# A change to a kernel

A Trainium2 kernel in raw Bass. Each change is traced through the code before it is run; then its result is given, and at the end why.

## The inputs

From the reference program:

~~~python
kernel_name = 'mk_conv_preact_d2_conv_nhwc256_r4_9e721c'
~~~

The reference program's inputs, by name, type and shape:

~~~text
x: float32 [8, 32, 32, 64]
L0_conv_wg: float32 [3, 3, 64]
L0_conv_wg1: float32 [3, 3, 64]
L0_conv_g_gamma: float32 [64]
L0_conv_g_beta: float32 [64]
L0_conv_g_mean: float32 [64]
L0_conv_g_var: float32 [64]
L0_conv_g1_gamma: float32 [64]
L0_conv_g1_beta: float32 [64]
L0_conv_g1_mean: float32 [64]
L0_conv_g1_var: float32 [64]
L0_conv_out_gamma: float32 [64]
L0_conv_out_beta: float32 [64]
L0_conv_out_mean: float32 [64]
L0_conv_out_var: float32 [64]
L1_conv_w_offset: float32 [3, 3, 64, 27]
L1_conv_b_offset: float32 [27]
L1_conv_filt: float32 [64, 64, 3, 3]
~~~

## The kernel

This version passes the check below. Parts that the changes do not touch are left out, as marked.

~~~python
import concourse.bass as bass
from concourse import mybir
from contextlib import ExitStack
import numpy as np
B, H, W, C = 8, 32, 32, 64
P = 128
UNITS = B
SIDES = P // H
WS = W // SIDES
WC = WS * C
GROUP_SIZE = 2
GROUPS = C // GROUP_SIZE
K2 = 9
OFFS = 3 * K2
DT, BN_EPS, GN_EPS = 0.2, 0.001, 1e-05
STEPS = 5
NDIR = 5
# ... lines 18 to 23 left out
PAIRS = WS // 2
# ... lines 25 to 32 left out
RING = 4
# ... lines 34 to 39 left out
C_MASK = len(NAMES) * P
C_BASE = C_MASK + C
C_ALL = C_BASE + WS * 2 * K2
CONST_PARTS = ((0, PLACE["diff"]), (PLACE["diff"], PLACE["smooth"]), (PLACE["smooth"], PLACE["minus"]),
               (PLACE["minus"], C_MASK), (C_MASK, C_ALL))
EYE, DIFF, SMOOTH, SHIFTS, PLACES = range(len(CONST_PARTS))
# ... lines 46 to 55 left out
OWN, TO_RIGHT, TO_BELOW, TO_LEFT, TO_ABOVE = range(NDIR)
TURNED_COEF = {"O": OWN, "R": TO_LEFT, "U": TO_BELOW, "L": TO_RIGHT, "B": TO_ABOVE, "C": NDIR, "F": NDIR + 1}
AT_Y = 3 * C + 2 * WC + H
AT_RIGHT, AT_BELOW = (C, AT_Y), (AT_Y, C)
AT_LEFT, AT_ABOVE = (2 * C + WC, AT_Y + WC), (AT_Y + WC, 2 * C + WC)
AT_OWN = AT_Y + 2 * WC + H
# ... lines 62 to 103 stand in the diff
copy1@15 tC+3 copy0@16 copy1@16 copy0@17 relu+3 copy1@17 copy0@18 copy1@18 squares2+3 squares1+4 root2+3
copy0@19 haloc+3 copy1@19 main2+3 root1+4 main1+4 sig+3 cb0+4 gxs+4 copy0@20 gys+4 copy1@20 log+4 gate0+4 cb1+4
exp+4 copy0@21 dcopy+4 c0+4 copy1@21 gate1+4 pcopy+4 copy0@22 edgec+4 copy1@22 tR+4 copy0@23 tL+4 tU+4 tB+4 tO+4
tF+4 copy1@23 tC+4 copy0@24 copy1@24 copy0@25 relu+4 copy1@25 copy0@26 copy1@26 squares2+4 squares1+5 root2+4
copy0@27 haloc+4 copy1@27 main2+4 root1+5 main1+5 sig+4 cb0+5 gxs+5 copy0@28 gys+5 copy1@28 log+5 gate0+5 cb1+5
exp+5 copy0@29 dcopy+5 c0+5 copy1@29 gate1+5 pcopy+5 copy0@30 edgec+5 copy1@30 tR+5 copy0@31 tL+5 tU+5 tB+5 tO+5
tF+5 copy1@31 tC+5 copy0@32 copy1@32 copy0@33 relu+5 copy1@33 copy0@34 copy1@34 squares2+5 squares1+6 root2+5
copy0@35 haloc+5 copy1@35 main2+5 root1+6 main1+6 sig+5 cb0+6 gxs+6 copy0@36 gys+6 copy1@36 log+6 gate0+6 cb1+6
exp+6 copy0@37 dcopy+6 c0+6 copy1@37 gate1+6 pcopy+6 copy0@38 edgec+6 copy1@38 tR+6 copy0@39 tL+6 tU+6 tB+6 tO+6
tF+6 copy1@39 tC+6 copy0@40 copy1@40 copy0@41 relu+6 copy1@41 copy0@42 copy1@42 squares2+6 squares1+7 root2+6
copy0@43 haloc+6 copy1@43 main2+6 root1+7 main1+7 sig+6 cb0+7 gxs+7 copy0@44 gys+7 copy1@44 log+7 gate0+7 cb1+7
exp+7 copy0@45 dcopy+7 c0+7 copy1@45 gate1+7 pcopy+7 copy0@46 edgec+7 copy1@46 tR+7 copy0@47 tL+7 tU+7 tB+7 tO+7
tF+7 copy1@47 tC+7 copy0@48 copy1@48 copy0@49 relu+7 copy1@49 copy0@50 copy1@50 squares2+7 root2+7 copy0@51
haloc+7 copy1@51 main2+7 sig+7 copy0@52 copy1@52 copy0@53 copy1@53 copy0@54 copy1@54 copy0@55 copy1@55 copy0@56
# ... lines 118 to 127 stand in the diff
conv0b+2 conv0+2 filt@4 flip0@5 conv1a+2 conv1b+2 flip1@5 conv1+2 filt@5 flip0@6 edge+2 own+2 flip1@6 fR+2
filt@6 flip0@7 stx0+2 sty0+2 fL+2 fU+2 sto0+2 fB+2 stx1+2 fO+2 sty1+2 fF+2 flip1@7 sto1+2 fC+2 filt@7 flip0@8
stx2+2 sty2+2 sto2+2 flip1@8 stx3+2 sty3+2 filt@8 sto3+2 sum1+3 flip0@9 stx4+2 sty4+2 sto4+2 flip1@9 back+2
filt@9 flip0@10 sum2+2 flip1@10 filt@10 sq2+2 flip0@11 sq1+3 halo+2 flip1@11 turn2+2 filt@11 off+2 turn+3 gx+3
init+3 row+2 flip0@12 gy+3 conv0a+3 flip1@12 conv0b+3 conv0+3 filt@12 flip0@13 conv1a+3 conv1b+3 flip1@13
conv1+3 filt@13 flip0@14 edge+3 own+3 flip1@14 fR+3 filt@14 flip0@15 stx0+3 sty0+3 fL+3 fU+3 sto0+3 fB+3 stx1+3
fO+3 sty1+3 fF+3 flip1@15 sto1+3 fC+3 filt@15 flip0@16 stx2+3 sty2+3 sto2+3 flip1@16 stx3+3 sty3+3 filt@16
sto3+3 sum1+4 flip0@17 stx4+3 sty4+3 sto4+3 flip1@17 back+3 filt@17 flip0@18 sum2+3 flip1@18 filt@18 sq2+3
# ... lines 136 to 161 left out
FILLS = {"sum1": [("sum1", 0, "dve", "mean1")],
# ... lines 163 to 166 left out
         "conv0": [("conv0", 5, "act", "gate0")],
         "conv1": [("conv1", 5, "act", "gate1")],
         "own": [("own", 1, "dve", "coef0")],
         "edge": [("edge", 5, "act", "edgec")],
         "fR": [("tR", 5, "act", "tR")],
         "fL": [("tL", 5, "act", "tL")],
         "fF": [("tF", 5, "act", "tF")],
         "fC": [("tC", 5, "act", "tC")],
# ... lines 175 to 181 stand in the diff
         "off": [("off", 3, "act", "sig")],
         "row": [("row", 2, "dve", "rowc")]}
FIRST_FILLS = {"turn": [("main1", 5, "act", "main1"), ("edges1", 6, "dve", "edges1")],
# ... lines 185 to 191 stand in the diff
PLAN = [(u,) + fill for name, u in PE_ORDER
        for fill in (u == 0 and FIRST_FILLS.get(name) or FILLS.get(name, []))]
AT = {fill[:2]: n for n, fill in enumerate(PLAN)}
EMPTIED = {}
for engine, order in (("act", ACT_ORDER), ("dve", DVE_ORDER)):
    when = {piece: n for n, piece in enumerate(order)}
    mine = sorted((when[f[4], f[0]], n) for n, f in enumerate(PLAN) if f[3] == engine)
    for count, (_, n) in enumerate(mine):
        EMPTIED[PLAN[n][:2]] = (engine, count + 1)
def build_program(nc, x_in, taps_in, offw_in, filt_in, offb_in, const_in, out_dram):
    f32, u32 = mybir.dt.float32, mybir.dt.uint32
    ALU, ACT, AX = mybir.AluOpType, mybir.ActivationFunctionType, mybir.AxisListType
    table = nc.dram_tensor("table", [ENTRIES, ENTRY], f32, kind="Internal").ap()
    table_y = table.rearrange("(b y x) e -> b y x e", b=B, y=TY)
    with ExitStack() as ctx:
        def sb(name, shape, dt=f32):
            return ctx.enter_context(nc.sbuf_tensor(name, shape, dt))
        def sem(name):
            return ctx.enter_context(nc.semaphore(name))
# ... lines 211 to 213 left out
        same_c = const[:, C_MASK:C_MASK + C]
# ... lines 215 to 217 left out
        ones = sb("ones", [P, P])
# ... lines 219 to 227 left out
        x1 = [x_ring[u % RING] for u in range(UNITS)]
        xc2 = sb("xc2", [P, WC])
        squares2 = sb("squares2", [P, WC])
        xn = sb("xn", [P, WC])
# ... lines 232 to 238 left out
        xc, squares = (p_arr, xc2), (r_arr, squares2)
        y_T = squares2[:, :]
        d_arr = sb("d_arr", [P, WC])
        c0 = sb("c0", [P, WC])
        force = sb("force", [P, WC])
        edge = sb("edge", [P, 2 * C])
        sum_x, dif_x = c0[:, 0:WC - 2 * C], force[:, 0:WC - 2 * C]
        coef = sb("coef", [P, NDIR, WC])
# ... lines 247 to 253 stand in the diff
        scalars = sb("scalars", [P, 4])
        one, b_const, log_const, minus_one = (scalars[:, i:i + 1] for i in range(4))
        unused = sb("unused", [P, UNUSED])
        pos = sb("pos", [P, WS * 2 * K2])
        low = sb("low", [P, WS * 2 * K2])
# ... lines 259 to 265 left out
        own_0, own_x = pixels[:, 0, 0:2, :], pixels[:, 1, 0:2, :]
# ... lines 267 to 270 left out
        banks = ctx.enter_context(nc.psum_tensor("banks", [P, 8, WC], f32))
# ... lines 272 to 278 left out
        s_const = [sem(f"const_in{i}") for i in range(len(CONST_PARTS))]
        s_taps, s_offw, s_filt, s_offb = (
            sem(n) for n in ("taps_in", "offw_in", "filt_in", "offb_in"))
        s_x = [sem(f"x_in{u}") for u in range(UNITS)]
        s_ones = sem("ones_set")
# ... lines 284 to 293 left out
        s_preset_bank = sem("bank_written_once")
# ... lines 295 to 298 left out
        s_full = sem("bank_full")
        s_act = sem("bank_emptied_by_act")
        s_dve = sem("bank_emptied_by_dve")
        s_rows = [[sem(f"row_{what}{i}_ready") for i in (1, 2)] for what in ("sums", "squares")]
        s_square = [sem(f"squares{i}_ready") for i in (1, 2)]
        s_sd = [sem(f"sd{i}_ready") for i in (1, 2)]
        s_xn = sem("xn_ready")
# ... lines 306 to 313 left out
        s_edge_rows = sem("moved_edge_rows_ready")
        s_d = sem("d_copied")
        s_c0 = sem("c0_ready")
        s_edge = sem("edge_ready")
        s_coef = sem("coefficients_ready")
# ... lines 319 to 325 stand in the diff
        s_prod = sem("products_ready")
        s_h = sem("h_ready")
        s_y = sem("y_scaled")
        s_back = sem("y_turned_back")
        s_layer = sem("layer_added")
# ... lines 331 to 351 left out
        def bank(u, what):
            return banks[:, PLAN[AT[u, what]][2], :]
        def full(u, what):
            return AT[u, what] + 1
        def emptied(u, what):
            engine, count = EMPTIED[u, what]
            return {"act": s_act, "dve": s_dve}[engine], count
        def turned_free(engine, u, what):
            if u:
                engine.wait_ge(s_full, full(u - 1, {"1": "conv1", "2": "off"}[what[-1]]))
# ... lines 362 to 369 left out
        def source(m):
            return banks[:, (3, 2)[m % 2], :]
# ... lines 372 to 375 left out
        EDGE = slice(H, 2 * P - H)
        EDGE_T = slice(LEFT * P + H, (RIGHT + 1) * P - H)
# ... lines 378 to 383 left out
        def load_side(engine, u, i):
            engine.dma_start(x1[u][i * H:(i + 1) * H, :],
                             x_in[u * H:(u + 1) * H, i * WC:(i + 1) * WC]).then_inc(s_x[u], 16)
        def store_sides(engine, u, first, cols, sides):
            for s in sides:
                at = s * WC + first * C
                engine.dma_start(out_dram[u * H:(u + 1) * H, at:at + cols * C],
                                 x1[u][s * H:(s + 1) * H, first * C:(first + cols) * C]).then_inc(s_store, 16)
# ... lines 392 to 401 left out
        def _(sp):
            def load_const(i):
                a, b = CONST_PARTS[i]
                sp.dma_start(const[:, a:b], const_in[:, a:b]).then_inc(s_const[i], 16)
# ... lines 406 to 428 left out
            def write_table(u):
                sp.wait_ge(*emptied(u, "halo"))
# ... lines 431 to 434 left out
            def fetch_far(u, first, last):
                if first == 0:
                    sp.wait_ge(s_table, 16 * TABLE_DMAS * (u + 1))
                    sp.wait_ge(*emptied(u, "row"))
# ... lines 439 to 450 left out
            for u in range(UNITS):
# ... lines 452 to 454 left out
                for g in range(GROUPS_U):
# ... lines 456 to 460 left out
                    if g == 0 and RING <= u + RING - 1 < UNITS:
                        sp.wait_ge(s_store, 16 * SIDES * (u * GROUPS_U + 1))
# ... lines 463 to 466 left out
            sp.wait_ge(s_store, 16 * SIDES * (UNITS * GROUPS_U + 1))
# ... lines 468 to 475 left out
        own_0 = own_0.rearrange("p a (w c) -> p (a w) c", c=C)
        own_x = own_x.rearrange("p a (w c) -> p (a w) c", c=C)
        @block.gpsimd
        def _(pool):
            def first_own_sums():
                gx, gy = wc(gates[:, 0, :]), wc(gates[:, 1, :])
                pool.wait_ge(*emptied(0, "conv0"))
                pool.tensor_tensor(own_x[:, 1:WS - 1, :], gx[:, 2:WS, :], gx[:, 0:WS - 2, :], ALU.subtract).then_inc(s_pool_own, 1)
                pool.wait_ge(*emptied(0, "conv1"))
                pool.tensor_tensor(own_0[:, :, 1:C - 1], gy[:, :, 2:C], gy[:, :, 0:C - 2], ALU.subtract).then_inc(s_pool_own, 1)
                pool.tensor_tensor(own_0[:, :, 0:1], gy[:, :, 1:2], gy[:, :, C - 1:C], ALU.subtract).then_inc(s_pool_own, 1)
# ... lines 487 to 492 stand in the diff
            ins.then_inc(s_scalars, 1)
            pool.memset(xT[:, :, :, :].rearrange("p i d n -> p (i d n)"), 0.0)
            pool.memset(xn2[:, 0, :], 0.0)
            for at in (0, C + WC, 2 * C + 2 * WC):
# ... lines 497 to 513 left out
                        ).then_inc(arrived(col, k), 16)
        @block.vector
        def _(dve):
            steps = [0]
            def seq(ins):
# ... lines 519 to 539 stand in the diff
            def variance(u, which):
                dve.wait_ge(s_full, full(u, f"sq{which}"))
                dve.tensor_scalar(gve[which - 1][:, :], bank(u, f"sq{which}")[:, 0:GROUPS], GN_EPS, None, ALU.add)\
                   .then_inc(s_dve, 1)
            def scale(u, which, dst):
                i = which - 1
# ... lines 546 to 552 left out
            def set_constants():
                dve.memset(ones[:, :], 1.0 / (H * W * GROUP_SIZE)).then_inc(s_ones, 1)
# ... lines 555 to 574 left out
            def gate_shifts():
                dve.wait_ge(s_const[PLACES], 16)
# ... lines 577 to 579 left out
            def conv_weights():
                dve.wait_ge(s_const[PLACES], 16)
# ... lines 582 to 586 left out
            def differences():
                dve.wait_ge(s_xn, 1)
                dve.tensor_tensor(sum_x, xn[:, 2 * C:], xn[:, 0:WC - 2 * C], ALU.add).then_inc(s_dif, 1)
                dve.tensor_tensor(dif_x, xn[:, 2 * C:], xn[:, 0:WC - 2 * C], ALU.subtract).then_inc(s_dif, 1)
            def turned_edges(u, what):
                dve.wait_ge(s_full, full(u, what))
# ... lines 593 to 595 left out
                for dh in ROW_ORDER:
                    ins = dve.tensor_copy(*shifted_rows(rows(xT[:, int(what[-1]) - 1, dh, EDGE_T]), rows(bank(u, what)[:, EDGE]), dh))
                    ins.then_inc(s_dve if dh == ROW_ORDER[-1] else s_edge_rows, 1)
# ... lines 599 to 608 left out
            def force_term(u):
                dve.wait_ge(s_d, u + 1)
                if u:
                    dve.wait_ge(s_h, u * STEPS)
                else:
                    dve.wait_ge(s_full, full(u, "gx"))
                dve.tensor_tensor(force[:, :], dp, xn[:, :], ALU.mult).then_inc(s_force, 1)
            def gate_term(u, i):
                dve.wait_ge(*emptied(u, f"conv{i}"))
                dve.wait_ge(s_d, u + 1)
# ... lines 619 to 639 left out
                dve.tensor_tensor(below[:, :, C - 1:C], q[:, :, 0:1], dy[:, :, 0:1], ALU.subtract)
                dve.tensor_tensor(up[:, :, 1:C], q[:, :, 0:C - 1], dy[:, :, 0:C - 1], ALU.add)
                dve.tensor_tensor(up[:, :, 0:1], q[:, :, C - 1:C], dy[:, :, C - 1:C], ALU.add).then_inc(s_coef, 1)
            def own_coefficient(u):
                dve.wait_ge(s_full, full(u, "own"))
# ... lines 645 to 658 stand in the diff
                dve.wait_ge(s_full, full(u, "own"))
                dve.wait_ge(s_d, u + 1)
                if u:
                    dve.wait_ge(s_h, STEPS * u)
                else:
                    first_rims()
                dve.scalar_tensor_tensor(own_prod, own_of(u), 6.0, d_arr[:, :], ALU.add, ALU.mult).then_inc(s_first, 1)
# ... lines 666 to 677 left out
            def seed(u, m):
                n = u * STEPS + m
                dve.wait_ge(s_c0, u + 1)
                if m % 2 == 0:
                    dve.wait_ge(*emptied(u, "tC"))
                dve.wait_ge(s_prod, 5 * n)
                if u == 0:
                    dve.tensor_tensor(target(m), (c0[:, :], c0_T)[1 - m % 2], target(m), ALU.mult).then_inc(s_seeded, 1)
                    return
                if m % 2 == 0:
                    dve.wait_ge(*emptied(u, "tF"))
                seq(dve.tensor_tensor(target(m), (c0[:, :], c0_T)[1 - m % 2], target(m), ALU.mult))
                dve.tensor_tensor(target(m), (force[:, :], force_T)[1 - m % 2], target(m), ALU.add).then_inc(s_seeded, 1)
            def products_x(u, m):
# ... lines 692 to 694 left out
                else:
                    dve.wait_ge(s_init, u + 1)
                    dve.wait_ge(s_edge, u + 1)
                    dve.wait_ge(*emptied(u, "edge"))
                    if u == 0:
                        dve.wait_ge(s_setup, 1)
                if m % 2:
                    for what in "RL":
                        dve.wait_ge(*emptied(u, "t" + what))
# ... lines 704 to 706 left out
                ins = dve.tensor_tensor(prod[:, right:right + WC], k[:, TO_RIGHT * WC:(TO_RIGHT + 1) * WC], h, ALU.mult)
                if odd:
                    first, far = P - H, WC - 2 * P + H
                    ins = dve.tensor_tensor(both(right - H, left + WC - right + H, [1, H]),
                                            two_of(k, TO_RIGHT * WC + first, gap + far, [1, H]), two_of(h, first, far, [1, H]),
                                            ALU.mult)
                ins.then_inc(s_prod, 1)
            def products_y(u, m):
# ... lines 715 to 718 left out
                if odd:
                    for what in "UB":
                        dve.wait_ge(*emptied(u, "t" + what))
# ... lines 722 to 730 left out
            def own_product(u, m):
                h = source(m)
                if m == 0:
                    dve.wait_ge(s_init, u + 1)
# ... lines 735 to 737 left out
                if m % 2:
                    dve.wait_ge(*emptied(u, "tO"))
                dve.tensor_tensor(own_prod, coefficients(m)[:, 0:WC], h, ALU.mult).then_inc(s_prod, 1)
            def final_add(u):
                dve.wait_ge(s_back, u + 1)
                dve.tensor_tensor(x1[u][:, :], banks[:, 3, :], x1[u][:, :], ALU.add).then_inc(s_layer, 1)
# ... lines 744 to 748 left out
            def positions(u, what, first, last):
# ... lines 750 to 754 left out
                else:
                    done = u + 2 if u else 1
                    if u == 0:
                        dve.wait_ge(s_const[PLACES], 16)
                    else:
                        dve.wait_ge(s_corners, u)
                dve.wait_ge(s_full, full(u, what))
# ... lines 762 to 772 left out
            def far_addresses(u):
                dve.wait_ge(s_full, full(u, "row"))
# ... lines 775 to 777 left out
                dve.tensor_scalar(far_at[0:n, u % 2, :], bank(u, "row")[0:n, 0:P], float(u * TY * TX + LO * TX + LO),
                                  4.0 * ENTRY, ALU.add, ALU.mult).then_inc(s_dve, 1)
            def corner_weights(u):
                dy, dx = wo(ps)[:, :, 0:K2], wo(ps)[:, :, K2:2 * K2]
                corner = corner_w[:, u % 2, :, :].rearrange("p w (k j) -> p w k j", j=4)
                dve.wait_ge(*emptied(u, "off"))
# ... lines 784 to 818 left out
            def weigh(col, weights, a, b, entries):
                return dve.tensor_tensor(weighted[:, col % 2, :, a:b, :].rearrange("p q k c -> p k q c"),
                                         entries.rearrange("p k (q c) -> p k q c", c=C),
                                         weights[:, a:b, :].unsqueeze(3).to_broadcast([P, b - a, 4, C]), ALU.mult)
            set_constants()
# ... lines 824 to 833 stand in the diff
                    bn_shifts()
                elif name == "bnpc":
                    gate_taps()
                elif name == "shw":
                    gate_shifts()
# ... lines 839 to 850 left out
                elif name == "scale1":
                    if n:
                        dve.wait_ge(s_init, n)
                        dve.wait_ge(s_force, n)
                    scale(n, 1, grouped(xn[:, :])).then_inc(s_xn, 1)
# ... lines 856 to 906 left out
        def _(act):
            steps = [0]
            def seq(ins):
                steps[0] += 1
                ins.then_inc(s_a, 1)
                act.wait_ge(s_a, steps[0])
# ... lines 913 to 927 left out
            def turned_main(u, what):
                act.wait_ge(s_full, full(u, what))
# ... lines 930 to 932 left out
                for dh in ROW_ORDER:
                    ins = act.activation(*shifted_rows(rows(xT[:, int(what[-1]) - 1, dh, 0:PAIRS * P]), rows(bank(u, what)), dh),
                                         ACT.Copy)
                    ins.then_inc(s_act if dh == ROW_ORDER[-1] else s_main_rows, 1)
            def gate_half(u, i):
                act.wait_ge(s_full, full(u, f"conv{i}"))
                act.activation(gates[:, i, :], bank(u, f"conv{i}"), ACT.Relu).then_inc(s_act, 1)
            def preset_gate(u, g):
                act.wait_ge(s_bias, 1)
                if u == 0 and g == 1:
                    act.wait_ge(s_preset_bank, 1)
                else:
                    act.wait_ge(*emptied(u, ("main1", "conv0")[g]))
                act.activation(wc(bank(u, f"conv{g}")), every_col(bias[:, g, :], WS), ACT.Copy).then_inc(s_preset[g], 1)
            def turned_coefficient(u, what):
                act.wait_ge(s_full, full(u, "t" + what))
# ... lines 949 to 954 left out
                act.activation(coef_T[:, TURNED_COEF[what], :], bank(u, "t" + what), ACT.Copy).then_inc(s_act, 1)
            def normed_output(u):
                act.wait_ge(s_h, (u + 1) * STEPS)
                act.wait_ge(s_bn_out, 1)
                act.activation(y_T, target(0), ACT.Relu, bias=bn_shift[:, 2:3], scale=bn_scale[:, 2:3]).then_inc(s_y, 1)
            def copy_part(col, r):
# ... lines 961 to 964 left out
                act.activation(sampled_T[:, col % 2, a * P:b * P], turned[:, 0:(b - a) * P], ACT.Copy).then_inc(s_sT, 1)
# ... lines 966 to 971 left out
            for name, n in ACT_ORDER:
# ... lines 973 to 979 left out
                elif name == "gxs":
                    act.wait_ge(s_full, full(n, "gx"))
                    seq(act.activation(b_sq, b_sq, ACT.Square, scale=0.5))
                    act.activation(t_arr, b_sq, ACT.Identity, bias=b_const, scale=2.5).then_inc(s_b, 1)
                elif name == "gys":
                    act.wait_ge(s_full, full(n, "gy"))
# ... lines 986 to 995 left out
                elif name == "dcopy":
                    act.wait_ge(s_dp, n + 1)
                    act.activation(d_arr[:, :], dp, ACT.Copy).then_inc(s_d, 1)
                elif name == "c0":
                    act.wait_ge(s_d, n + 1)
                    if n:
                        act.wait_ge(s_seeded, n * (STEPS - 1))
                    else:
                        act.wait_ge(s_full, full(n, "gy"))
                    act.activation(c0[:, :], d_arr[:, :], ACT.Identity, bias=minus_one, scale=5.0).then_inc(s_c0, 1)
                elif name == "pcopy":
                    act.wait_ge(*emptied(n, "conv1" if n else "conv0"))
                    act.wait_ge(s_p, n + 1)
                    act.activation(p_ps, p_arr[:, :], ACT.Copy).then_inc(s_p_ps, 1)
                elif name == "edgec":
                    act.wait_ge(s_full, full(n, "edge"))
                    act.activation(coef[:, TO_RIGHT, WC - C:WC], bank(n, "edge")[:, 0:C], ACT.Copy)
                    act.activation(coef[:, TO_LEFT, 0:C], bank(n, "edge")[:, C:2 * C], ACT.Copy).then_inc(s_act, 1)
                elif name == "biasc":
                    act.wait_ge(s_full, full(0, "bias"))
                    act.activation(bias[:, :, :].rearrange("p g c -> p (g c)"), bank(0, "bias")[:, 0:2 * C], ACT.Copy)\
# ... lines 1017 to 1022 stand in the diff
                    turned_coefficient(n, name[1])
                elif name == "relu":
                    normed_output(n)
                elif name == "haloc":
                    act.wait_ge(s_full, full(n, "halo"))
                    act.activation(xn2[:, WS + 1, :], bank(n, "halo")[:, 0:C], ACT.Copy).then_inc(s_act, 1)
                elif name == "sig":
# ... lines 1030 to 1035 left out
                elif name == "sides":
                    act.wait_ge(*emptied(n, "halo"))
# ... lines 1038 to 1046 left out
        def _(pe):
            def wait_bank_empty(u, what):
                n = AT[u, what]
                before = [f for f in PLAN[:n] if f[2] == PLAN[n][2]]
                if before and before[-1][3]:
                    pe.wait_ge(*emptied(*before[-1][:2]))
            def mm(dst, lhsT, rhs, start=False, stop=False):
# ... lines 1054 to 1062 stand in the diff
                    ins = flip(bank(u, main)[:, i * P:(i + 1) * P], src[:, i * P:(i + 1) * P], eye, i == 0)
                ins.then_inc(s_full, 1)
                wait_bank_empty(u, edges)
                flip(bank(u, edges)[:, 0:P], src[:, (PAIRS - 1) * P:PAIRS * P], M["prev"])
                flip(bank(u, edges)[:, P:2 * P], src[:, 0:P], M["next"]).then_inc(s_full, 1)
            x, last = xn[:, :], WC - C
            inner = slice(C, WC - C)
            def first_gradient_x(u):
                wait_bank_empty(u, "gx")
# ... lines 1072 to 1079 left out
                mm(dst[:, last:], M["smooth_at_right"], x[:, last - C:last], stop=True).then_inc(s_full, 1)
            def first_gradient_y(u):
                wait_bank_empty(u, "gy")
# ... lines 1083 to 1091 left out
                mm(dst[:, inner], M["diff"], sum_x, stop=True).then_inc(s_full, 1)
            def gradient_x(u):
                wait_bank_empty(u, "gx")
# ... lines 1095 to 1100 left out
                mm(dst[:, last:], M["smooth_at_right"], x[:, last - C:last], stop=True).then_inc(s_full, 1)
            def gradient_y(u):
                wait_bank_empty(u, "gy")
# ... lines 1104 to 1110 left out
                mm(dst[:, last:], M["diff_at_right"], x[:, last - C:last], stop=True).then_inc(s_full, 1)
            def spread(dst, moved, w3, width, first, last, stop):
                reach = {slot: {LEFT: -2, RIGHT: WS}.get(slot, 2 * slot) - 1 for slot in SLOT_ORDER}
                slots = [slot for slot in SLOT_ORDER if reach[slot] < last and reach[slot] + 4 > first]
                for slot in slots:
                    at = reach[slot]
                    a, b = max(at, first), min(at + 4, last)
                    ins = mm(dst[:, a * width:b * width], moved[:, slot * P:(slot + 1) * P],
# ... lines 1119 to 1124 left out
            def moved_rows(u, which, i):
                if i < 2:
                    order = [p for p in DVE_ORDER if p[0] in ("edges1", "edges2")]
                    pe.wait_ge(s_edge_rows, 2 * order.index((f"edges{which}", u)) + i + 1)
                    order = [p for p in ACT_ORDER if p[0] in ("main1", "main2")]
                    pe.wait_ge(s_main_rows, 2 * order.index((f"main{which}", u)) + i + 1)
                else:
                    pe.wait_ge(*emptied(u, f"edges{which}"))
                    pe.wait_ge(*emptied(u, f"main{which}"))
            def depthwise(u, g, i):
# ... lines 1135 to 1139 left out
                ins = spread(dst, xT[:, 0, dh, :], conv_w[:, g, dh, :], C, 0, WS, i == 2)
                if i == 2:
                    ins.then_inc(s_full, 1)
            def offsets(u, what, first, last):
# ... lines 1144 to 1147 left out
                for i, dh in enumerate(ROW_ORDER):
                    moved_rows(u, 2, i)
                    ins = spread(dst, xT[:, 1, dh, :], off_w[:, dh, :], OFFS, first, last, i == 2)
                ins.then_inc(s_full, 1)
            def own_rims(u):
                pe.wait_ge(s_gated, 2 * u + 2)
                pe.wait_ge(s_force, u + 1)
                pe.wait_ge(*emptied(u, "conv0"))
                gx, dst = wc(gates[:, 0, :]), bank(u, "own")
# ... lines 1157 to 1159 left out
                mm(dst[:, C:2 * C], minus, gx[:, WS - 2, :], stop=True).then_inc(s_full, 1)
            def own_sums(u):
                pe.wait_ge(s_gated, 2 * u + 2)
                pe.wait_ge(s_force, u + 1)
                pe.wait_ge(*emptied(u, "conv0"))
                pe.wait_ge(*emptied(u, "conv1"))
                gx, gy, dst = wc(gates[:, 0, :]), wc(gates[:, 1, :]), wc(bank(u, "own"))
# ... lines 1167 to 1173 left out
                mm(dst[:, :, 0:1], minus, gy[:, :, C - 1:C], stop=True).then_inc(s_full, 1)
            def edges(u):
                pe.wait_ge(s_edge, u + 1)
                mm(bank(u, "edge")[:, 0:C], M["next"], edge[:, 0:C], True)
                mm(bank(u, "edge")[:, C:2 * C], M["prev"], edge[:, C:2 * C], stop=True).then_inc(s_full, 1)
            def turn_coefficient(u, what):
                if what in "RL":
                    pe.wait_ge(*emptied(u, "edge"))
# ... lines 1182 to 1188 stand in the diff
                    pe.wait_ge(s_force, u + 1)
                wait_bank_empty(u, "t" + what)
                src = {"C": c0[:, :], "F": force[:, :]}.get(what)
                if src is None:
                    src = coef[:, TURNED_COEF[what], :]
                for j in range(PAIRS):
                    ins = flip(pair(bank(u, "t" + what), PAIRS - 1 - j), pair(src, j), eye, j == 0)
                ins.then_inc(s_full, 1)
# ... lines 1197 to 1204 left out
            def step_x(u, m):
# ... lines 1206 to 1209 left out
                elif u:
                    pe.wait_ge(*emptied(u - 1, "row"))
# ... lines 1212 to 1231 left out
            def first_force(m):
                pe.wait_ge(s_seeded, m)
                if m % 2:
                    pe.wait_ge(*emptied(0, "tF"))
# ... lines 1236 to 1245 left out
            def step_own(u, m):
                product_ready(u, m, 5)
                for j in range(PAIRS):
                    ins = add(pair(target(m), PAIRS - 1 - j), cells(AT_OWN + j * P), eye)
                ins.then_inc(s_h, 1)
            def far_rows(u):
                pe.wait_ge(s_index, u + 2)
                at, n = (FAR_W + 1) * K2 - FAR_TAPS[u], FAR_TAPS[u]
                mm(bank(u, "row")[0:n, 0:P], entries[:, at:at + n], eye, True, True).then_inc(s_full, 1)
            def turn_back(u):
                pe.wait_ge(s_y, u + 1)
                for j in range(PAIRS):
                    ins = flip(pair(banks[:, 3, :], j), pair(y_T, PAIRS - 1 - j), eye, j == 0)
                ins.then_inc(s_back, 1)
            def flips(col, r):
# ... lines 1261 to 1265 left out
                for k in range(a, b):
# ... lines 1267 to 1269 left out
                    for q in range(4):
                        ins = flip(turned[:, (k - a) * P:(k - a + 1) * P],
                                   weighted[:, col % 2, q, 2 * k:2 * k + 2, :].rearrange("p k c -> p (k c)"),
                                   eye, q == 0, q == 3)
                ins.then_inc(s_part, 1)
            def filtered(col):
# ... lines 1276 to 1279 left out
                for k in range(TAP_PAIRS):
                    ins = mm(out_ps[big % 2][:, j * C:(j + 1) * C], sampled_T[:, col % 2, k * P:(k + 1) * P],
                             filt[:, k, :], k == 0, k == TAP_PAIRS - 1)
                ins.then_inc(s_out, 1)
            for name, n in PE_ORDER:
                if name == "sum1":
                    if n == 0:
                        pe.wait_ge(s_ones, 1)
                        warm_up(WARM_UP[0])
# ... lines 1289 to 1303 stand in the diff
                    pe.wait_ge(s_xn, n + 1)
                    if n == 0:
                        pe.wait_ge(s_const[EYE], 16)
                    turn(n, "main1", "edges1", xn[:, :])
                elif name == "gx":
                    if n == 0:
                        pe.wait_ge(s_const[SMOOTH], 16)
                    (gradient_x if n else first_gradient_x)(n)
                elif name == "gy":
                    if n == 0:
                        pe.wait_ge(s_const[DIFF], 16)
                    (gradient_y if n else first_gradient_y)(n)
                elif name[:4] == "conv":
                    if (name, n) == ("conv0a", 0):
                        pe.wait_ge(s_conv_w, 1)
                    depthwise(n, int(name[4]), "ab".find(name[5:]) if name[5:] else 2)
                elif name == "own":
                    if n == 0:
# ... lines 1322 to 1331 stand in the diff
                    edges(n)
                elif name == "biasm":
                    pe.wait_ge(s_shift_w, 1)
                    mm(bank(0, "bias")[:, 0:2 * C], ones[:, :], shift_w[:, :, :].rearrange("p g c -> p (g c)"), True, True)\
                      .then_inc(s_full, 1)
# ... lines 1337 to 1344 left out
                elif name[:-1] == "sto":
                    step_own(n, int(name[-1]))
                elif name == "back":
                    turn_back(n)
                elif name == "row":
# ... lines 1350 to 1356 stand in the diff
                    mm(bank(n, "halo")[:, 0:C], M["halo"], xn2[:, 1, :], True, True).then_inc(s_full, 1)
                elif name == "turn2":
                    turn(n, "main2", "edges2", xn2_own())
                elif name == "offa":
                    pe.wait_ge(s_offw, 16)
# ... lines 1362 to 1373 left out
def constants():
# ... lines 1375 to 1384 left out
    diff, smooth = below - above, below + 2 * same_row + above
# ... lines 1386 to 1416 left out
    both = np.stack([even, odd], 0)
# ... lines 1418 to 1446 left out
~~~

## The check

Each version is built for the chip and then run in the instruction-level simulator with its race detector on. The run must end, and the outputs must be finite and agree with the reference within bounds. A version can fail by a data race, a semaphore race, a deadlock, NaN or inf, wrong values, a read of memory that it has not written, or a refusal by the build. The simulator fills memory that was never written with NaN and refuses most reads of bytes that still belong to an earlier tile. The race detector takes semaphore waits and drains, with what follows from them, as order. Queue order serves between TensorE's matmuls and transposes, except in the row-tile case below; on another engine it does not order a compute instruction's write after an earlier compute instruction's read, whatever the distance. It also counts as data races, when nothing orders them, two engines on one PSUM bank and 32-partition quadrant, reads included; two matmuls from different row tiles of one tiling mode into one bank and quadrant; and two Pool instructions in which different Q7 cores both read or both write the same 16 partitions, the cores being counted from each operand's start partition. A wait on an engine's compute instruction covers its earlier compute instructions. Most reads of SBUF or PSUM bytes last written under another tensor's name are refused, padding included.

## Change 1, to the kernel above

~~~diff
--- before.py
+++ after.py
@@ -62,42 +62,42 @@
 PROD_ALL = AT_OWN + WC
 DVE_PIECES = """
 rows1+0 mean1+0 bnpa+0 rowsq1+0 bnpb+0 var1+0 bnpc+0 shw+0 scale1+0 dif+0 cells+0 edges1+0 bnout+0 den+0 diff+0
-force+0 dgx+0 coefx+0 dgy+0 px0+0 coefy+0 py0+0 vown+0 prod0+0 coef0+0 seed1+0 px1+0 py1+0 prod1+0 seed2+0 px2+0
-py2+0 prod2+0 seed3+0 px3+0 py3+0 prod3+0 seed4+0 px4+0 py4+0 prod4+0 rows1+1 mean1+1 final+0 rows2+0 mean2+0
-rowsq2+0 var2+0 scale2+0 rowsq1+1 edges2+0 samp0+0 var1+1 scale1+1 samp1+0 edges1+1 samp2+0 rowc+0 den+1 diff+1
-dgx+1 force+1 coefx+1 dgy+1 coefy+1 px0+1 py0+1 vown+1 prod0+1 seed1+1 coef0+1 rows1+2 px1+1 py1+1 prod1+1 px2+1
-seed2+1 mult@0 py2+1 prod2+1 seed3+1 px3+1 py3+1 prod3+1 mult@1 px4+1 seed4+1 py4+1 prod4+1 mult@2 final+1
-rows2+1 mult@3 mean2+1 mean1+2 rowsq2+1 rowsq1+2 var2+1 scale2+1 var1+2 edges2+1 add@0 scale1+2 samp1+1 mult@4
+force+0 dgx+0 coefx+0 dgy+0 px0+0 coefy+0 py0+0 vown+0 prod0+0 seed1+0 px1+0 py1+0 prod1+0 seed2+0 px2+0 py2+0
+prod2+0 seed3+0 px3+0 py3+0 prod3+0 seed4+0 px4+0 py4+0 prod4+0 rows1+1 mean1+1 rows2+0 final+0 mean2+0 rowsq2+0
+var2+0 scale2+0 rowsq1+1 edges2+0 samp0+0 var1+1 scale1+1 samp1+0 edges1+1 samp2+0 rowc+0 den+1 diff+1 dgx+1
+force+1 coefx+1 dgy+1 coefy+1 px0+1 py0+1 vown+1 prod0+1 seed1+1 coef0+1 rows1+2 px1+1 py1+1 prod1+1 px2+1
+seed2+1 mult@0 py2+1 prod2+1 seed3+1 px3+1 py3+1 prod3+1 mult@1 px4+1 seed4+1 py4+1 prod4+1 mult@2 rows2+1
+final+1 mult@3 mean2+1 mean1+2 rowsq2+1 rowsq1+2 var2+1 scale2+1 var1+2 edges2+1 add@0 scale1+2 samp1+1 mult@4
 edges1+2 samp2+1 rowc+1 mult@5 den+2 mult@6 diff+2 dgx+2 force+2 mult@7 coefx+2 dgy+2 coefy+2 px0+2 py0+2 vown+2
 prod0+2 seed1+2 coef0+2 mult@8 px1+2 py1+2 prod1+2 px2+2 seed2+2 py2+2 prod2+2 seed3+2 rows1+3 px3+2 add@1 py3+2
-prod3+2 mult@9 px4+2 seed4+2 py4+2 prod4+2 mult@10 final+2 rows2+2 mult@11 mean2+2 mean1+3 rowsq2+2 rowsq1+3
+prod3+2 mult@9 px4+2 seed4+2 py4+2 prod4+2 mult@10 rows2+2 final+2 mult@11 mean2+2 mean1+3 rowsq2+2 rowsq1+3
 var2+2 scale2+2 var1+3 edges2+2 add@2 scale1+3 samp1+2 mult@12 edges1+3 samp2+2 rowc+2 mult@13 den+3 mult@14
 diff+3 dgx+3 force+3 mult@15 coefx+3 dgy+3 coefy+3 px0+3 py0+3 vown+3 prod0+3 seed1+3 coef0+3 mult@16 px1+3
 py1+3 prod1+3 px2+3 seed2+3 py2+3 prod2+3 seed3+3 rows1+4 px3+3 add@3 py3+3 prod3+3 mult@17 px4+3 seed4+3 py4+3
-prod4+3 mult@18 final+3 rows2+3 mult@19 mean2+3 mean1+4 rowsq2+3 rowsq1+4 var2+3 scale2+3 var1+4 edges2+3 add@4
+prod4+3 mult@18 rows2+3 final+3 mult@19 mean2+3 mean1+4 rowsq2+3 rowsq1+4 var2+3 scale2+3 var1+4 edges2+3 add@4
 scale1+4 samp1+3 mult@20 edges1+4 samp2+3 rowc+3 mult@21 den+4 mult@22 diff+4 dgx+4 force+4 mult@23 coefx+4
 dgy+4 coefy+4 px0+4 py0+4 vown+4 prod0+4 seed1+4 coef0+4 mult@24 px1+4 py1+4 prod1+4 px2+4 seed2+4 py2+4 prod2+4
-seed3+4 rows1+5 px3+4 add@5 py3+4 prod3+4 mult@25 px4+4 seed4+4 py4+4 prod4+4 mult@26 final+4 rows2+4 mult@27
+seed3+4 rows1+5 px3+4 add@5 py3+4 prod3+4 mult@25 px4+4 seed4+4 py4+4 prod4+4 mult@26 rows2+4 final+4 mult@27
 mean2+4 mean1+5 rowsq2+4 rowsq1+5 var2+4 scale2+4 var1+5 edges2+4 add@6 scale1+5 samp1+4 mult@28 edges1+5
 samp2+4 rowc+4 mult@29 den+5 mult@30 diff+5 dgx+5 force+5 mult@31 coefx+5 dgy+5 coefy+5 px0+5 py0+5 vown+5
 prod0+5 seed1+5 coef0+5 mult@32 px1+5 py1+5 prod1+5 px2+5 seed2+5 py2+5 prod2+5 seed3+5 rows1+6 px3+5 add@7
-py3+5 prod3+5 mult@33 px4+5 seed4+5 py4+5 prod4+5 mult@34 final+5 rows2+5 mult@35 mean2+5 mean1+6 rowsq2+5
+py3+5 prod3+5 mult@33 px4+5 seed4+5 py4+5 prod4+5 mult@34 rows2+5 final+5 mult@35 mean2+5 mean1+6 rowsq2+5
 rowsq1+6 var2+5 scale2+5 var1+6 edges2+5 add@8 scale1+6 samp1+5 mult@36 edges1+6 samp2+5 rowc+5 mult@37 den+6
 mult@38 diff+6 dgx+6 force+6 mult@39 coefx+6 dgy+6 coefy+6 px0+6 py0+6 vown+6 prod0+6 seed1+6 coef0+6 mult@40
 px1+6 py1+6 prod1+6 px2+6 seed2+6 py2+6 prod2+6 seed3+6 rows1+7 px3+6 add@9 py3+6 prod3+6 mult@41 px4+6 seed4+6
-py4+6 prod4+6 mult@42 final+6 rows2+6 mult@43 mean2+6 mean1+7 rowsq2+6 rowsq1+7 var2+6 scale2+6 var1+7 edges2+6
+py4+6 prod4+6 mult@42 rows2+6 final+6 mult@43 mean2+6 mean1+7 rowsq2+6 rowsq1+7 var2+6 scale2+6 var1+7 edges2+6
 add@10 scale1+7 samp1+6 mult@44 edges1+7 samp2+6 rowc+6 mult@45 den+7 mult@46 diff+7 dgx+7 force+7 mult@47
 coefx+7 dgy+7 coefy+7 px0+7 py0+7 vown+7 prod0+7 seed1+7 coef0+7 mult@48 px1+7 py1+7 prod1+7 px2+7 seed2+7 py2+7
-prod2+7 seed3+7 px3+7 add@11 py3+7 prod3+7 mult@49 px4+7 seed4+7 py4+7 prod4+7 mult@50 final+7 rows2+7 mult@51
+prod2+7 seed3+7 px3+7 add@11 py3+7 prod3+7 mult@49 px4+7 seed4+7 py4+7 prod4+7 mult@50 rows2+7 final+7 mult@51
 mean2+7 rowsq2+7 var2+7 scale2+7 edges2+7 mult@52 add@12 samp1+7 samp2+7 rowc+7 mult@53 mult@54 mult@55 mult@56
 add@13 mult@57 mult@58 mult@59 add@14 mult@60 mult@61 mult@62 mult@63 add@15"""
 ACT_PIECES = """
-squares1+0 root1+0 biasc+0 cb1+0 main1+0 gxs+0 cb0+0 gys+0 log+0 exp+0 dcopy+0 c0+0 gate0+0 pcopy+0 gate1+0
-edgec+0 tF+0 tL+0 tR+0 tC+0 tB+0 tU+0 tO+0 relu+0 squares1+1 squares2+0 root2+0 haloc+0 main2+0 sides+0 root1+1
-sig+0 main1+1 cb0+1 gys+1 gxs+1 log+1 gate0+1 cb1+1 exp+1 dcopy+1 c0+1 gate1+1 pcopy+1 edgec+1 tR+1 tL+1 tU+1
-tB+1 tO+1 tF+1 tC+1 copy0@0 copy1@0 copy0@1 relu+1 copy1@1 copy0@2 copy1@2 squares2+1 squares1+2 root2+1 copy0@3
-haloc+1 copy1@3 main2+1 root1+2 main1+2 sig+1 cb0+2 gxs+2 copy0@4 gys+2 copy1@4 log+2 gate0+2 cb1+2 exp+2
-copy0@5 dcopy+2 c0+2 copy1@5 gate1+2 pcopy+2 copy0@6 edgec+2 copy1@6 tR+2 copy0@7 tL+2 tU+2 tB+2 tO+2 tF+2
+squares1+0 root1+0 biasc+0 cb1+0 main1+0 gxs+0 cb0+0 gys+0 log+0 exp+0 dcopy+0 c0+0 gate0+0 pcopy+0 init+0
+gate1+0 edgec+0 tF+0 tL+0 tR+0 tC+0 tB+0 tU+0 tO+0 relu+0 squares1+1 squares2+0 root2+0 haloc+0 main2+0 sides+0
+root1+1 sig+0 main1+1 cb0+1 gys+1 gxs+1 log+1 gate0+1 cb1+1 exp+1 dcopy+1 c0+1 gate1+1 pcopy+1 edgec+1 tR+1 tL+1
+tU+1 tB+1 tO+1 tF+1 tC+1 copy0@0 copy1@0 copy0@1 relu+1 copy1@1 copy0@2 copy1@2 squares2+1 squares1+2 root2+1
+copy0@3 haloc+1 copy1@3 main2+1 root1+2 main1+2 sig+1 cb0+2 gxs+2 copy0@4 gys+2 copy1@4 log+2 gate0+2 cb1+2
+exp+2 copy0@5 dcopy+2 c0+2 copy1@5 gate1+2 pcopy+2 copy0@6 edgec+2 copy1@6 tR+2 copy0@7 tL+2 tU+2 tB+2 tO+2 tF+2
 copy1@7 tC+2 copy0@8 copy1@8 copy0@9 relu+2 copy1@9 copy0@10 copy1@10 squares2+2 squares1+3 root2+2 copy0@11
 haloc+2 copy1@11 main2+2 root1+3 main1+3 sig+2 cb0+3 gxs+3 copy0@12 gys+3 copy1@12 log+3 gate0+3 cb1+3 exp+3
 copy0@13 dcopy+3 c0+3 copy1@13 gate1+3 pcopy+3 copy0@14 edgec+3 copy1@14 tR+3 copy0@15 tL+3 tU+3 tB+3 tO+3 tF+3
@@ -118,10 +118,10 @@
 copy1@56 copy0@57 copy1@57 copy0@58 copy1@58 copy0@59 copy1@59 copy0@60 copy1@60 copy0@61 copy1@61 copy0@62
 copy1@62 copy0@63 copy1@63"""
 PE_PIECES = """
-sum1+0 sq1+0 biasm+0 turn+0 gx+0 gy+0 conv0a+0 conv0b+0 conv1a+0 conv0+0 conv1b+0 conv1+0 init+0 edge+0 fF+0
-fL+0 own+0 stx0+0 fR+0 fC+0 fB+0 sty0+0 fU+0 sto0+0 fO+0 stf1+0 stx1+0 sty1+0 sto1+0 stf2+0 stx2+0 sty2+0 sto2+0
-stf3+0 stx3+0 sty3+0 sto3+0 stf4+0 stx4+0 sty4+0 sto4+0 sum1+1 back+0 sum2+0 sq2+0 halo+0 turn2+0 offa+0 sq1+1
-off+0 turn+1 gy+1 row+0 conv0a+1 gx+1 conv0b+1 conv0+1 init+1 conv1a+1 conv1b+1 conv1+1 edge+1 own+1 fR+1 stx0+1
+sum1+0 sq1+0 biasm+0 turn+0 gx+0 gy+0 conv0a+0 conv0b+0 conv1a+0 conv0+0 conv1b+0 conv1+0 edge+0 fF+0 fL+0 own+0
+stx0+0 fR+0 fC+0 fB+0 sty0+0 fU+0 sto0+0 fO+0 stf1+0 stx1+0 sty1+0 sto1+0 stf2+0 stx2+0 sty2+0 sto2+0 stf3+0
+stx3+0 sty3+0 sto3+0 stf4+0 stx4+0 sty4+0 sto4+0 sum1+1 back+0 sum2+0 sq2+0 halo+0 turn2+0 offa+0 sq1+1 off+0
+turn+1 gy+1 row+0 conv0a+1 gx+1 conv0b+1 conv0+1 init+1 conv1a+1 conv1b+1 conv1+1 edge+1 own+1 fR+1 stx0+1
 sty0+1 fL+1 fU+1 sto0+1 fB+1 stx1+1 fO+1 sty1+1 fF+1 sto1+1 fC+1 sum1+2 stx2+1 flip0@0 sty2+1 sto2+1 flip1@0
 stx3+1 sty3+1 filt@0 sto3+1 flip0@1 stx4+1 sty4+1 sto4+1 flip1@1 back+1 filt@1 flip0@2 sum2+1 flip1@2 filt@2
 sq2+1 flip0@3 sq1+2 halo+1 flip1@3 turn2+1 filt@3 off+1 turn+2 gx+2 init+2 row+1 flip0@4 gy+2 conv0a+2 flip1@4
@@ -175,7 +175,7 @@
          "fU": [("tU", 0, "act", "tU")],
          "fB": [("tB", 0, "act", "tB")],
          "fO": [("tO", 1, "act", "tO")],
-         "sum2": [("sum2", 3, "dve", "mean2")],
+         "sum2": [("sum2", 2, "dve", "mean2")],
          "sq2": [("sq2", 2, "dve", "var2")],
          "halo": [("halo", 3, "act", "haloc")],
          "turn2": [("main2", 2, "act", "main2"), ("edges2", 3, "dve", "edges2")],
@@ -185,7 +185,7 @@
                "offa": [("offa", 4, "act", "sig")],
                "biasm": [("bias", 2, "act", "biasc")],
                "conv1": [("conv1", 4, "act", "gate1")],
-               "own": [("own", 1, "dve", "coef0")],
+               "own": [("own", 1, "dve", "vown")],
                "fF": [("tF", 6, "act", "tF")],
                "fR": [("tR", 6, "act", "tR")],
                "fB": [("tB", 4, "act", "tB")]}
@@ -247,7 +247,10 @@
         coef_T = sb("coef_T", [P, NDIR + 2, WC])
         c0_T, force_T = coef_T[:, NDIR, :], coef_T[:, NDIR + 1, :]
         prod = sb("prod", [P, PROD_ALL])
-        row_sums = [[sb(f"row_{what}{i}", [P, GROUPS]) for i in (1, 2)] for what in ("sums", "squares")]
+        image_sums = [sb(f"image_sums{i}", [P, GROUPS]) for i in range(2)]
+        out_sum = sb("out_sum", [P, 1])
+        out_sums = sb("out_sums", [P, C])
+        row_squares = [sb(f"row_squares{i}", [P, GROUPS]) for i in (1, 2)]
         gve = [sb(f"gve{i}", [P, GROUPS]) for i in (1, 2)]
         grstd = [sb(f"grstd{i}", [P, GROUPS]) for i in (1, 2)]
         gtmp = [sb(f"gtmp{i}", [P, GROUPS]) for i in (1, 2)]
@@ -319,7 +322,7 @@
         s_force = sem("force_ready")
         s_pool_own = sem("own_sums_of_image_0_by_step")
         s_own = sem("own_sums_of_image_0_ready")
-        s_rim = sem("rims_of_own_sums_added")
+        s_own_coef = sem("own_coefficient_of_image_0_ready")
         s_gated = sem("gates_times_d_ready")
         s_init = sem("h_set")
         s_seeded = sem("target_seeded")
@@ -487,6 +490,10 @@
                 pool.tensor_tensor(own_0[:, :, C - 1:C], gy[:, :, 0:1], gy[:, :, C - 2:C - 1], ALU.subtract).then_inc(s_pool_own, 1)
                 pool.wait_ge(s_pool_own, 4)
                 pool.tensor_tensor(own_0[:, 1:WS - 1, :], own_0[:, 1:WS - 1, :], own_x[:, 1:WS - 1, :], ALU.add).then_inc(s_own, 1)
+                pool.wait_ge(*emptied(0, "own"))
+                pool.wait_ge(s_d, 1)
+                pool.tensor_tensor(coef[:, OWN, :], own_0.rearrange("p w c -> p (w c)"), d_arr[:, :], ALU.mult)\
+                    .then_inc(s_own_coef, 1)
             pool.memset(corner_w[:, :, :, :].rearrange("p t w k -> p (t w k)")[:, 0:ENTRY], 0.0).then_inc(s_zeros, 1)
             for tile, value in ((one, 1.0), (b_const, 3.5), (log_const, -0.4), (minus_one, -1.0)):
                 ins = pool.memset(tile, value)
@@ -519,21 +526,28 @@
                 steps[0] += 1
                 ins.then_inc(s_v, 1)
                 dve.wait_ge(s_v, steps[0])
-            def sum_rows(u, which, what):
-                i = which - 1
-                if what == 0 and which == 1:
-                    dve.wait_ge(s_x[u], 16 * SIDES)
-                elif what == 0:
-                    dve.wait_ge(s_layer, u + 1)
-                else:
-                    dve.wait_ge(s_square[i], u + 1)
-                data = x1[u] if what == 0 else squares[i]
-                dve.tensor_reduce(row_sums[what][i][:, :], data[:, :].rearrange("p (w g j) -> p g w j", g=GROUPS, j=GROUP_SIZE),
-                                  AX.XY, ALU.add).then_inc(s_rows[what][i], 1)
+            def rows_by_group(dst, data):
+                return dve.tensor_reduce(dst, data.rearrange("p (w g j) -> p g w j", g=GROUPS, j=GROUP_SIZE), AX.XY, ALU.add)
+            def sum_rows(u):
+                dve.wait_ge(s_x[u], 16 * SIDES)
+                if u >= 2:
+                    dve.wait_ge(s_full, full(u - 2, "sum2"))
+                rows_by_group(image_sums[u % 2][:, :], x1[u][:, :]).then_inc(s_rows[0][0], 1)
+            def sum_output(u):
+                dve.wait_ge(s_y, u + 1)
+                if u:
+                    dve.wait_ge(s_full, full(u - 1, "sum2"))
+                seq(dve.tensor_reduce(out_sum[:, :], y_T, AX.X, ALU.add))
+                dve.tensor_scalar(out_sums[:, :], same_c, out_sum[:, 0:1], None, ALU.mult).then_inc(s_rows[0][1], 1)
+            def sum_squares(u, which):
+                dve.wait_ge(s_square[which - 1], u + 1)
+                rows_by_group(row_squares[which - 1][:, :], squares[which - 1][:, :]).then_inc(s_rows[1][which - 1], 1)
             def centre(u, which):
                 i = which - 1
                 if u:
                     dve.wait_ge((s_xn, s_xn2)[i], u)
+                if which == 2:
+                    dve.wait_ge(s_layer, u + 1)
                 dve.wait_ge(s_full, full(u, f"sum{which}"))
                 dve.tensor_tensor(grouped(xc[i][:, :]), grouped(x1[u][:, :]),
                                   per_group(bank(u, f"sum{which}")[:, 0:GROUPS], WS), ALU.subtract).then_inc(s_dve, 1)
@@ -645,14 +659,14 @@
                 dve.wait_ge(s_d, u + 1)
                 if u:
                     dve.wait_ge(s_prod, 5 * STEPS * u)
-                dve.tensor_tensor(coef[:, OWN, :], own_of(u), d_arr[:, :], ALU.mult).then_inc(s_dve, 1)
+                dve.tensor_tensor(coef[:, OWN, :], bank(u, "own"), d_arr[:, :], ALU.mult).then_inc(s_dve, 1)
             def first_rims():
                 dve.wait_ge(s_own, 1)
                 dve.wait_ge(s_full, full(0, "own"))
                 rims = own_0[:, 0:WS:WS - 1, :]
                 dve.tensor_tensor(rims, bank(0, "own")[:, 0:2 * C].rearrange("p (s c) -> p s c", c=C), rims, ALU.add)\
-                   .then_inc(s_rim, 1)
-                dve.wait_ge(s_rim, 1)
+                   .then_inc(s_dve, 1)
+                dve.wait_ge(*emptied(0, "own"))
             def own_of(u):
                 return bank(u, "own") if u else own_0.rearrange("p w c -> p (w c)")
             def first_own_factor(u):
@@ -824,10 +838,12 @@
             for name, n in DVE_ORDER:
                 if name == "mean1":
                     centre(n, 1)
-                elif name in ("rows1", "rows2"):
-                    sum_rows(n, int(name[-1]), 0)
+                elif name == "rows1":
+                    sum_rows(n)
+                elif name == "rows2":
+                    sum_output(n)
                 elif name in ("rowsq1", "rowsq2"):
-                    sum_rows(n, int(name[-1]), 1)
+                    sum_squares(n, int(name[-1]))
                 elif name == "bnpa":
                     bn_scales()
                 elif name == "bnpb":
@@ -1017,6 +1033,10 @@
                        .then_inc(s_act, 1)
                     act.wait_ge(*emptied(0, "bias"))
                     act.activation(unused[:, 0:1], one, ACT.Copy).then_inc(s_bias, 1)
+                elif name == "init":
+                    act.wait_ge(s_xn, 1)
+                    act.wait_ge(s_preset_bank, 1)
+                    act.activation(source(0), xn[:, :], ACT.Copy).then_inc(s_init, 1)
                 elif name in ("cb0", "cb1"):
                     preset_gate(n, int(name[-1]))
                 elif name[0] == "t":
@@ -1054,9 +1074,11 @@
                 return pe.matmul(dst, lhsT, rhs, start=start, stop=stop, skip_group_check=True)
             def flip(dst, data, moved, start=True, stop=True):
                 return pe.matmul(dst, data, moved, start=start, stop=stop, is_transpose=True, skip_group_check=True)
-            def group_sum(u, what, sums):
+            def group_sum(u, what, *sums):
                 wait_bank_empty(u, what)
-                mm(bank(u, what)[:, 0:GROUPS], ones[:, :], sums[:, :], True, True).then_inc(s_full, 1)
+                for i, by_group in enumerate(sums):
+                    ins = mm(bank(u, what)[:, 0:GROUPS], ones[:, :], by_group, i == 0, i == len(sums) - 1)
+                ins.then_inc(s_full, 1)
             def turn(u, main, edges, src):
                 wait_bank_empty(u, main)
                 for i in range(PAIRS):
@@ -1182,7 +1204,10 @@
                 elif what in "UB":
                     pe.wait_ge(s_coef, u + 1)
                 elif what == "O":
-                    pe.wait_ge(*emptied(u, "own"))
+                    if u:
+                        pe.wait_ge(*emptied(u, "own"))
+                    else:
+                        pe.wait_ge(s_own_coef, 1)
                 elif what == "C":
                     pe.wait_ge(s_c0, u + 1)
                 else:
@@ -1289,15 +1314,17 @@
                     else:
                         pe.wait_ge(s_coef, n)
                     pe.wait_ge(s_rows[0][0], n + 1)
-                    group_sum(n, "sum1", row_sums[0][0])
+                    group_sum(n, "sum1", image_sums[n % 2][:, :])
                     if n == 0:
                         pe.wait_ge(s_x[0], 16 * SIDES)
-                        mm(bank(0, "conv1"), ones[:, :], x1[0][:, :], True, True).then_inc(s_preset_bank, 1)
+                        for of_engine in (bank(0, "conv1"), source(0)):
+                            ins = mm(of_engine, ones[:, :], x1[0][:, :], True, True)
+                        ins.then_inc(s_preset_bank, 1)
                         warm_up(WARM_UP[1])
                 elif name in ("sq1", "sq2"):
                     i = int(name[-1]) - 1
                     pe.wait_ge(s_rows[1][i], n + 1)
-                    group_sum(n, name, row_sums[1][i])
+                    group_sum(n, name, row_squares[i][:, :])
                     if (name, n) == ("sq1", 0):
                         warm_up(WARM_UP[2])
                 elif name == "turn":
@@ -1322,10 +1349,7 @@
                         pe.wait_ge(s_const[SHIFTS], 16)
                     (own_sums if n else own_rims)(n)
                 elif name == "init":
-                    if n:
-                        pe.wait_ge(*emptied(n - 1, "off"))
-                    else:
-                        pe.wait_ge(s_const[EYE], 16)
+                    pe.wait_ge(*emptied(n - 1, "off"))
                     pe.wait_ge(s_xn, n + 1)
                     mm(source(0), eye, xn[:, :], True, True).then_inc(s_init, 1)
                 elif name == "edge":
@@ -1350,7 +1374,7 @@
                     far_rows(n)
                 elif name == "sum2":
                     pe.wait_ge(s_rows[0][1], n + 1)
-                    group_sum(n, "sum2", row_sums[0][1])
+                    group_sum(n, "sum2", image_sums[n % 2][:, :], out_sums[:, 0:C:2], out_sums[:, 1:C:2])
                 elif name == "halo":
                     pe.wait_ge(s_xn2, n + 1)
                     wait_bank_empty(n, "halo")
~~~

### Trace

**Step 1. Hunks in order.**
- Orders: DVE loses `coef0+0`, and `rows2+u` now precedes `final+u`. ACT gains `init+0` after `pcopy+0`. PE loses `init+0`.
- `sum2` moves from bank 3 to bank 2. `own` of image 0 is emptied by `vown` instead of `coef0`.
- Buffers: `row_sums` becomes `image_sums[2]`, `out_sum`, `out_sums`, `row_squares`.
- `s_rim` becomes `s_own_coef`. Pool gains a product into `coef[:, OWN, :]`.
- DVE gains `sum_rows`, `sum_output` and `sum_squares`. `centre` gains a wait on `s_layer`. `first_rims` increments `s_dve`.
- ACT `init` writes `source(0)`, which is bank 3.
- `group_sum` accumulates several operands. `fO+0` waits on `s_own_coef`. The preset also covers bank 3. PE `init` keeps only n ≥ 1.

**Step 2. Is the new mean2 the same number?** The old one summed `x1` after `final_add`. The new one adds the image's sums and y's sums. `bn_shift[:, 2:3]` is a per-partition bias on `y_T`, so its partitions are channels (two columns of 64). Reducing 512 free elements gives one sum per (column parity, channel). `same_c * out_sum` spreads it to [P, 64], and `0:C:2` and `1:C:2` are the two channels of each of 32 groups. With `ones` at 1/(H·W·2), three matmuls with start on i == 0 give mean(x) + mean(y). This needs `same_c` to hold plain ones; its contents are left out, though its name fits. The mask lies in `CONST_PARTS[4]`, and `gate_shifts` (`shw+0`) makes DVE wait on `s_const[PLACES]` long before `rows2+0`.

**Step 3. Does `out_sum` race on DVE?** The reduce goes through `seq`, which increments `s_v` and waits, so the pointer scalar reads a finished value. The Trainium skill says an unsynchronised statistic used as the next scalar is read stale, so this wait is needed and present. For u ≥ 1 the overwrite follows `dve.wait_ge(s_full, full(u - 1, "sum2"))`. That matmul came after `s_rows[0][1]` ≥ u, hence after the previous `tensor_scalar`. The same wait frees `out_sums`.

**Step 4. `image_sums` slots.** u=0 uses slot 0, u=1 slot 1. u=2 waits for full(0, "sum2"), which follows `sum1+0` on PE, so both readers are done. u=7 waits for `sum2+5`. Does that wait deadlock? `rows1+3` stands after `rows2+1` and `mean2+1` on DVE, and mean2+1 already needed `sum2+1`, so the wait is already met.

**Step 5. `rows2` before `final`.** DVE waits `s_y` ≥ u+1 from `relu+u`, which needs `s_h` = 5(u+1), fed by `prod4+u`, earlier on DVE. `back+u` needs only `s_y`; `sum2+u` follows it on PE and needs `rows2+u`. `final` needs `s_back`. No cycle appears. `mean2` reads `x1` after `dve.wait_ge(s_layer, u + 1)`, which replaces the wait lost from the old rows2. ACT's `squares2` overwrite of `y_T` must follow mean2's data, and mean2 stands after both the reduce and `final` (hence after PE's `turn_back`).

**Step 6. Bank 2 for `sum2`.** Bank 2 is `target(0)`, which also holds the last step's result that relu reads. PE writes `sum2` after `s_rows[0][1]`, which follows `s_y`, so relu has finished, and so have earlier DVE seeds. The plan's earlier tenant is `row` of u−1 or `bias`, waited on by `wait_bank_empty`. `sq2` in the same bank waits for mean2. Meanwhile `final` reads bank 3, a different bank.
Does `halo` in bank 3 now miss a wait on `final`? It waits `s_xn2`, raised by scale2, later than `final` on DVE; that covers it.

**Step 7. Written bits of bank 3 in image 0.** Init no longer comes from PE, so later steps without start depend on bits set earlier. `for of_engine in (bank(0, "conv1"), source(0))` runs a start matmul over all 512 columns and 128 partitions, setting every bit. The skill says ACT and DVE writes leave the bits alone. `first_force(1)` and step 1 then accumulate onto seed1's values. No printed image-0 fill before step 1 uses bank 3; the banks of `sq1`, gx, gy and `warm_up` are left out. The old init wrote bank 3 without `wait_bank_empty`, which rules out long tenants there, though not a short early one.

**Step 8. ACT init order.** It waits `s_xn` ≥ 1 and `s_preset_bank` ≥ 1; the increment sits on the second preset matmul, covering the first. DVE products wait `s_init` ≥ 1. Can two engines' increments of `s_init` be confused? PE's `init+1` waits `emptied(0, "off")`, from ACT's `sig+0`, later than ACT's init, so the increments are ordered.

**Step 9. What did PE's `s_init` cover before?** `scale1+1` overwrites `xn` after `s_init` ≥ 1, which no longer implies PE's `turn+0`, `gx+0`, `gy+0` reads. `mean1+1`, earlier on DVE, waited full(1, "sum1"), and `sum1+1` stands after all three on PE. That closes it. `px0+0` also waits `emptied(0, "edge")`, later on PE than conv1+0, so its old coverage survives. The removed EYE wait is held by `turn+0`.

**Step 10. `own` of image 0.** `EMPTIED` looks up ("vown", 0), which is in the order. `first_rims` increments `s_dve` once there and coef0+0's increment is gone, so the counts agree. Its following wait orders the rim write before `scalar_tensor_tensor`. For u ≥ 1, coef0 still increments.

**Step 11. Pool's product.** Operands `own_0`, `d_arr`, `coef` are all SBUF and start at partition 0, so each Q7 core keeps its own partitions. The `s_dve` wait implies DVE saw `s_own`, so Pool's own earlier add has landed. `s_d` covers `d_arr`.
- `dcopy+1` overwriting `d_arr`: ACT's `tO+0` earlier waited full(0, "tO"), behind `s_own_coef`.
- DVE's `prod2+0` reading `coef`: `prod1+0` waited `emptied(0, "tO")`, which comes after Pool.
- `coef0+1` overwriting: it waits full(1, "own"), after `fO+0` on PE.
- Gathers into `pixels`: their addresses come from `samp` pieces after `prod1+0`.

**Step 12. Pool blocked before something DVE needs?** Pool now stops until `vown+0`; `px0+0` needs `s_setup` before that. Where Pool calls `first_own_sums` relative to `s_setup` is left out. The printed memsets are set-up work, and no printed line puts `s_setup` after the call.

**Step 13. Weighing.** No printed line gives a fault. The riskiest new access is ACT's write of bank 3 followed by PE accumulation; the preset matmul with `act.wait_ge(s_preset_bank, 1)` closes it. Remaining doubt lies in unseen lines: the warm-up bank, the mask's values and Pool's call order. The forecast is a pass.

Verdict before the run: it passes the check (chance of passing: 83 in 100).

### Result

The version passed the check.

## Why change 1 passed

A near version failed with a data race:

~~~text
PsumBankConflict: PSUM bank conflict (core 0): PE WRITE(banks) and the earlier DVE READ(banks) both use PSUM bank 3, partitions 0-31, and nothing orders them: the earlier instruction is DVE instruction #86 and engine PE is only synchronized with DVE instructions through #85.
Prior Instruction I-5408 : DVE TensorTensor wait:S[y_turned_back]>=1 out=[dt.float32@x1_0_set:[[512, 128], [1, 512]]] in=[dt.float32@banks_set+1536:[[4096, 128], [1, 512]], dt.float32@x1_0_set:[[512, 128], [1, 512]]] op=AluOpType.add  update:S[layer_added]++1
[cut]
~~~

From that version to this one:

~~~diff
--- before.py
+++ after.py
@@ -176,5 +176,5 @@
          "fB": [("tB", 0, "act", "tB")],
          "fO": [("tO", 1, "act", "tO")],
-         "sum2": [("sum2", 3, "dve", "mean2")],
+         "sum2": [("sum2", 2, "dve", "mean2")],
          "sq2": [("sq2", 2, "dve", "var2")],
          "halo": [("halo", 3, "act", "haloc")],
@@ -547,4 +547,6 @@
                 if u:
                     dve.wait_ge((s_xn, s_xn2)[i], u)
+                if which == 2:
+                    dve.wait_ge(s_layer, u + 1)
                 dve.wait_ge(s_full, full(u, f"sum{which}"))
                 dve.tensor_tensor(grouped(xc[i][:, :]), grouped(x1[u][:, :]),
~~~

The easiest place to break was the new order `rows2` before `final`. PE's `sum2` waits for `s_rows[0][1]`, which `sum_output` raises before DVE reaches `final_add`, so it may write while `final_add` still reads `banks[:, 3, :]`. The near version had `"sum2": [("sum2", 3, "dve", "mean2")]`. Its message gives DVE #86, the add of `banks_set+1536` (bank 3) into `x1_0`, with PE synchronized only through #85. #85 is likely the `out_sums` instruction and the PE write likely the `sum2` matmul; the printed part names neither.

The rule comes from the message and the stated check: two engines on one PSUM bank and 32-partition quadrant need an order. The PSUM page of the Trainium skill calls the same overlap a hardware error. `("sum2", 2, "dve", "mean2")` removes the shared bank. Bank 2's last reader, relu, is ordered by `dve.wait_ge(s_y, u + 1)` in `sum_output`. The next printed bank-3 fill, `halo`, waits for `s_xn2`, raised after `final`.

The second hunk guards another pair: `mean2` reads the `x1` that `final_add` writes, and full(`sum2`) no longer implies that write. `dve.wait_ge(s_layer, u + 1)` orders them. A run without that wait alone: not run.

The trace in hindsight. The forecast was right. Step 6 decided it: `sum2` in bank 2, "`final` reads bank 3, a different bank", with `halo` covered by `s_xn2`. Step 5 closed the other pair through `s_layer`. Steps 2, 7, 11 and 12 rested partly on left-out lines: the mask's values, the banks of `sq1`, gx, gy and `warm_up`, the gathers, and where Pool calls `first_own_sums`. The simulator pass settles these doubts for the check: values agree, no bank-3 clash, no deadlock.

To carry over. When a piece is moved ahead of another on one engine, list what its semaphore used to imply for the consumer, and check that the consumer's PSUM bank and input buffers are not still used by the piece now left behind.
